# A change to a kernel

A Trainium2 kernel in raw Bass. Each change is traced through the code before it is run; then its result is given, and at the end why.

## The inputs

From the reference program:

~~~python
kernel_name = 'mk_xattn_seq_d1_seqx_r4_a8b0ba'
_drawn_inputs = setup_inputs
def setup_inputs(seed: int=0):
    np.random.seed(seed)
    _w = jnp.asarray
    def _rec_inputs():
        import jax
        import jax.numpy as jnp
        _rk = jax.random.key(seed)
        x = -0.0003929 + 0.9999 * jax.random.normal(jax.random.fold_in(_rk, 1), (1, 2048, 256), jnp.float32)
        _lenS = 2048 - jax.random.randint(jax.random.fold_in(_rk, 7), (1,), 0, max(1, 2048 // 4) + 1, jnp.int32)
        _lenS2 = 1601 - jax.random.randint(jax.random.fold_in(_rk, 8), (1,), 0, max(1, 1601 // 4) + 1, jnp.int32)
        _ctx_1024P = jax.random.normal(jax.random.fold_in(_rk, 11), (1, 16, 256), jnp.float32)
        _ctx_1024c = jax.random.dirichlet(jax.random.fold_in(_rk, 511), 0.3 * jnp.ones((16,), jnp.float32), (1, 1601))
        _ctx_1024t = jnp.einsum('bsk,bkd->bsd', _ctx_1024c, _ctx_1024P)
        _ctx_1024t = _ctx_1024t * jax.lax.rsqrt(jnp.mean(jnp.square(_ctx_1024t)) + 1e-12) * 0.953939
        ctx_1024 = 0.000227908 + 0.99994 * (_ctx_1024t + 0.3 * jax.random.normal(jax.random.fold_in(_rk, 611), (1, 1601, 256), jnp.float32))
        itok_BxS_0_255 = jax.random.randint(jax.random.fold_in(_rk, 12), (1, 2048), 0, 64, jnp.int32)
        return (x, ctx_1024, itok_BxS_0_255)
    x, ctx_1024, itok_BxS_0_255 = _rec_inputs()
    def _L0_xattn_setup():
        import jax, jax.numpy as jnp
        import numpy as np
        import math
        EPS_RMS = 1.1920929e-07
        EPS_DEN = 1e-06
        def rmsnorm(x, gamma):
            ms = jnp.mean(x * x, axis=-1, keepdims=True)
            return x * jax.lax.rsqrt(ms + EPS_RMS) * gamma
        key = jax.random.key(seed)
        ks = jax.random.split(key, 8)
        B, T, K, D = (4, 1024, 64, 256)
        x_tokens = jax.random.normal(ks[0], (B, T, D), dtype=jnp.float32)
        ctx = jax.random.normal(ks[1], (B, K, D), dtype=jnp.float32)
        idx = jnp.sort(jax.random.randint(ks[2], (B, T), 0, K), axis=-1)
        s = 1.0 / math.sqrt(D)
        Wq = jax.random.normal(ks[3], (D, D), dtype=jnp.float32) * s
        Wk = jax.random.normal(ks[4], (D, D), dtype=jnp.float32) * s
        Wv = jax.random.normal(ks[5], (D, D), dtype=jnp.float32) * s
        Wo = jax.random.normal(ks[6], (D, D), dtype=jnp.float32) * s
        return {'x_tokens': x_tokens, 'ctx': ctx, 'ctx_index_per_token': idx, 'gamma_q': jnp.ones((D,), jnp.float32), 'gamma_kv': jnp.ones((D,), jnp.float32), 'Wq': Wq, 'Wk': Wk, 'Wv': Wv, 'Wo': Wo}
    _L0_xattn_all = _L0_xattn_setup()
    _L0_xattn_in = {k: v for k, v in _L0_xattn_all.items() if k in ('gamma_q', 'gamma_kv', 'Wq', 'Wk', 'Wv', 'Wo')}
    del _L0_xattn_all
    return {'x': x, 'ctx_1024': ctx_1024, 'itok_BxS_0_255': itok_BxS_0_255, 'L0_xattn_gamma_q': _L0_xattn_in['gamma_q'], 'L0_xattn_gamma_kv': _L0_xattn_in['gamma_kv'], 'L0_xattn_Wq': _L0_xattn_in['Wq'], 'L0_xattn_Wk': _L0_xattn_in['Wk'], 'L0_xattn_Wv': _L0_xattn_in['Wv'], 'L0_xattn_Wo': _L0_xattn_in['Wo']}
def setup_inputs(seed=0):
    import zlib
    import numpy as np
    out = dict(_drawn_inputs(seed))
    spreads = {'L0_xattn_gamma_q': (1.0, 0.2), 'L0_xattn_gamma_kv': (1.0, 0.2)}
    factors = {}
    for name, (base, spread) in spreads.items():
        noise = np.random.default_rng([zlib.crc32(name.encode()), seed]).standard_normal(out[name].shape)
        drawn = base * np.exp(spread * noise) if base else spread * noise
        out[name] = jnp.asarray(drawn.astype(out[name].dtype))
    for name, factor in factors.items():
        out[name] = (out[name] * factor).astype(out[name].dtype)
    return out
~~~

## The kernel

This version passes the check below. Parts that the changes do not touch are left out, as marked.

~~~python
from contextlib import ExitStack
import numpy as np
import concourse.bass as bass
from concourse import mybir
F32 = mybir.dt.float32
F32R = mybir.dt.float32r
I32 = mybir.dt.int32
ALU = mybir.AluOpType
ACT = mybir.ActivationFunctionType
AX_X = mybir.AxisListType.X
P = 128
EPS_RMS = 1.1920929e-07
EPS_DEN = 1e-06
HEADS = 16
NEIGHBOURS = 3
KEYS = 1601
HALF = P // 2
# ... lines 18 to 20 left out
def local_attention(nc, x, x_t, ctx, ctx_t, index_row, index_cols, wq_t, wkv_t, wo_t, y):
    T, D = x.shape
    HD = D // HEADS
    C = D // P
    PAIR = 2 * P
    PAIRS = T // PAIR
    LAST = PAIRS - 1
    ND = NEIGHBOURS * D
    G = 2 * ND
# ... lines 30 to 39 stand in the diff
        def sem(name):
            return stack.enter_context(nc.semaphore(name))
        wq = sb("wq", [P, C, D])
        wkv = sb("wkv", [P, C, 2 * D])
        wo = sb("wo", [P, C, D])
# ... lines 45 to 51 stand in the diff
        off_centre = sb("off_centre", [P, T // P])
# ... lines 53 to 69 stand in the diff
        bound = sb("bound", [P, T // P])
        onehot = sb("onehot", [P, T], F32R)
        q = sb("q", [P, 2, 2, D])
        prod = sb("prod", [P, G])
# ... lines 74 to 78 left out
        inverse = sb("inverse", [P, 2 * HEADS])
        weight_n = sb("weight_n", [P, 2, NH])
        wv = sb("wv", [P, 2, G])
        part = sb("part", [P, 2, D])
        last_part = sb("last_part", [P, 2, D])
# ... lines 84 to 97 stand in the diff
        far_index = y_sb[:, 0, 1]
        far_start = sb("far_start", [P, 1])
        far_k = sb("far_k", [P, PAIRS, G])
        far_v = sb("far_v", [P, PAIRS, G])
        ps_k = stack.enter_context(nc.psum_tensor("ps_k", [P, G], F32))
# ... lines 103 to 111 stand in the diff
        in_v = sem("in_v")
        in_q = sem("in_q")
        in_o = sem("in_o")
        in_x_t = [sem(f"in_x_t_{part}") for part in range(X_T_PARTS)]
        in_x = [sem(f"in_x_{part}") for part in range(X_PARTS)]
        stored = sem("stored")
# ... lines 118 to 125 stand in the diff
        reach_part_turned = sem("reach_part_turned")
# ... lines 127 to 150 stand in the diff
        k_picked = sem("k_picked")
        v_picked = sem("v_picked")
        multiplied = sem("multiplied")
# ... lines 154 to 176 left out
        far_in = sem("far_in")
# ... lines 178 to 189 left out
        x_t_tiles = x_t.rearrange("(c p) t -> p c t", p=P)
# ... lines 191 to 197 stand in the diff
        BANK = 512
        last_t = [ps_v[:, a * BANK:a * BANK + D].rearrange("p (c t) -> p c t", c=C) for a in range(2)]
        last_y = [ps_v[:, 2 * BANK:2 * BANK + D], ps_k[:, 0:D]]
# ... lines 201 to 215 stand in the diff
        @block.sync
        def _(sp):
            def load_x_t(part):
                at = slice(X_T_CUTS[part] * PAIR, X_T_CUTS[part + 1] * PAIR)
                to = X_T_CUTS[part] % X_T_HELD * PAIR
                sp.dma_start(xt[:, :, to:to + at.stop - at.start], x_t_tiles[:, :, at]).then_inc(in_x_t[part], 16)
            def load_x(part):
                n = T // P // X_PARTS
                sp.dma_start(xs[:, part * n:(part + 1) * n], x_tiles[:, part * n:(part + 1) * n]).then_inc(in_x[part], 16)
# ... lines 225 to 239 stand in the diff
            load_x(2)
            load_x(3)
            sp.wait_ge(beyond_ready, 1)
# ... lines 243 to 251 stand in the diff
                store(p)
            sp.wait_ge(last_finished, 1)
            sp.dma_start(y_tiles[:, 2 * LAST - 2:2 * LAST], xs[:, 2 * LAST - 2:2 * LAST]).then_inc(stored, 16)
            for a in range(2):
                sp.wait_ge(last_finished, a + 2)
                n = 2 * LAST + a
                sp.dma_start(y_tiles[:, n], xs[:, n]).then_inc(stored, 16)
# ... lines 259 to 301 stand in the diff
                    wait_for(act, bound_ready, n)
                    nc.scalar.activation(x_sq[:], xs[:, n], ACT.Square, scale=SQUARE_SCALE,
                                         accum_out=bound[:, n:n + 1]).then_inc(bound_ready, 1)
            def copy_q(p):
                act.wait_ge(q_ready, p + 1)
                wait_for(act, multiplied, p - 1)
                nc.scalar.activation(q[:, p % 2], ps_qy[:], ACT.Copy).then_inc(q_copied, 1)
# ... lines 309 to 312 left out
            def copy_y(p):
# ... lines 314 to 318 left out
                nc.scalar.activation(y_buffer(p), ps_qy[:], ACT.Copy).then_inc(y_copied, 1)
            def weigh(p):
                act.wait_ge(scored, p + 1)
                wait_for(act, weighed, p)
                nc.scalar.activation(positive[:], score[:, p % 2], ACT.Relu).then_inc(clipped, 1)
# ... lines 324 to 332 stand in the diff
                    copy_y(p - 4)
                if p >= 3:
# ... lines 335 to 345 stand in the diff
            copy_turned(LAST - 4)
# ... lines 347 to 353 left out
            for a in range(2):
                act.wait_ge(last_turned, a + 1)
                nc.scalar.activation(o_t[:, LAST % 2, :, a * P:(a + 1) * P], last_t[a], ACT.Copy).then_inc(last_turned_copied, 1)
        @block.vector
# ... lines 358 to 395 stand in the diff
            nc.vector.tensor_reduce(reach_part[:], off_centre[:], AX_X, ALU.max,
                                    apply_absolute_value=True).then_inc(reach_part_ready, 1)
            take_mean(0)
            invert_norm(rescale, 0)
            dve.wait_ge(reach_part_turned, 1)
# ... lines 401 to 417 stand in the diff
                dve.wait_ge(far_cleared, 2)
                dve.wait_ge(far_key_ready, 1)
                dve.wait_ge(k_table["ready"], NEIGHBOURS)
# ... lines 421 to 434 stand in the diff
                                                ALU.mult).then_inc(far_alias_ready, 1)
                        dve.wait_ge(far_alias_ready, (b - 1) * PAIRS + p + 1)
                        nc.vector.scalar_tensor_tensor(out=far_index, in0=pair_index, scalar=KEYS + 1.0,
                                                       in1=far_alias, op0=ALU.min, op1=ALU.add).then_inc(far_index_ready, 1)
# ... lines 439 to 442 left out
                        for far, ps in ((far_k, ps_k), (far_v, ps_v)):
                            at = far[:, bass.ds(p, 1)].rearrange("p a g -> p (a g)")
                            nc.vector.tensor_tensor(at, at, ps[:], ALU.add).then_inc(far_added, 1)
                dve.wait_ge(far_added, 1 + 2 * PAIRS * (BLOCKS - 1))
            def join_far(p):
                with dve.If(is_beyond > 0):
# ... lines 449 to 452 left out
                    if p >= 2:
                        dve.wait_ge(v_picked, p - 1)
                        ps = values_bank(p - 2)
                        nc.vector.tensor_tensor(ps[:], ps[:], far_v[:, p - 2], ALU.add).then_inc(far_v_joined, 1)
                        dve.wait_ge(far_v_joined, p - 1)
            def multiply_keys(p):
                dve.wait_ge(k_picked, p + 1)
                dve.wait_ge(q_copied, p + 1)
                wait_for(dve, scored, p)
                nc.vector.tensor_tensor(prod[:].rearrange(by_pair, a=2, j=NEIGHBOURS),
# ... lines 463 to 468 stand in the diff
                nc.vector.tensor_reduce(score[:, p % 2], prod[:].rearrange("p (n d) -> p n d", d=HD), AX_X,
                                        ALU.add).then_inc(scored, 1)
# ... lines 471 to 494 left out
            def weigh_values(p, first=0, end=2):
# ... lines 496 to 498 left out
                at, n = slice(first * ND, end * ND), (end - first) * NH // 2
                return nc.vector.tensor_tensor(wv[:, p % 2, at].rearrange("p (n d) -> p n d", d=HD),
                                               values_bank(p)[:, at].rearrange("p (n d) -> p n d", d=HD),
                                               weight_n[:, p % 2, first * NH // 2:end * NH // 2].unsqueeze(2).to_broadcast([P, n, HD]),
# ... lines 503 to 509 stand in the diff
                    weigh_values(p - 2).then_inc(v_weighed, 1)
# ... lines 511 to 542 left out
            for a in range(2):
                dve.wait_ge(last_y_ready, a + 1)
                n = 2 * LAST + a
                nc.vector.tensor_tensor(xs[:, n], xs[:, n], last_y[a], ALU.add).then_inc(last_finished, 1)
        @block.gpsimd
# ... lines 548 to 585 stand in the diff
                w = wv[:, p % 2].rearrange(by_pair, a=2, j=NEIGHBOURS)
                nc.gpsimd.tensor_tensor(part[:], w[:, :, 0], w[:, :, 1], ALU.add).then_inc(half_summed, 1)
# ... lines 588 to 590 left out
            def normalise(p):
                pool.wait_ge(inverted, p + 1)
                wait_for(pool, v_weighed, p - 1)
                nc.gpsimd.tensor_tensor(weight_n[:, p % 2].rearrange("p (a j h) -> p a j h", a=2, j=NEIGHBOURS),
                                        weight[:, p % 2].rearrange("p (a j h) -> p a j h", a=2, j=NEIGHBOURS),
                                        inverse[:].rearrange("p (a h) -> p a h", a=2).unsqueeze(2).to_broadcast([P, 2, NEIGHBOURS, HEADS]),
                                        ALU.mult).then_inc(normalised, 1)
            def add_x(p):
# ... lines 599 to 605 stand in the diff
                    normalise(p + 1)
# ... lines 607 to 617 left out
            nc.gpsimd.tensor_tensor(part[:, 1], w[:, 1, 0], w[:, 1, 1], ALU.add).then_inc(half_summed, 1)
            pool.wait_ge(half_summed, LAST + 1)
            nc.gpsimd.tensor_tensor(o[:, (LAST - 1) % 2, 1], part[:, 1], w[:, 1, 2], ALU.add).then_inc(summed, 1)
            for p in (LAST - 4, LAST - 3, LAST - 2):
# ... lines 622 to 668 stand in the diff
                    pe.wait_ge(multiplied, PAIRS)
                else:
                    wait_for(pe, v_weighed, p)
                pick(values_bank(p), onehot[:, p * PAIR:(p + 1) * PAIR], table, 1).then_inc(v_picked, 1)
            def turn(p):
                pe.wait_ge(summed, p + 1)
                wait_for(pe, turned_copied, p)
                for a in range(2):
                    for c in range(C):
                        last = nc.tensor.transpose(ps_t[:, c, a * P:(a + 1) * P], o[:, p % 2, a, c * P:(c + 1) * P], ident[:])
                last.then_inc(turned, 1)
            def project_out_tile(p, a, to):
                for c in range(C):
                    last = nc.tensor.matmul(to, o_t[:, p % 2, c, a * P:(a + 1) * P], wo[:, c],
                                            start=c == 0, stop=c == C - 1)
                return last
            def project_out(p):
# ... lines 686 to 690 left out
                for a in range(2):
                    last = project_out_tile(p, a, ps_qy[:, a])
                last.then_inc(y_ready, 1)
            pe.wait_ge(ones_ready, 1)
            for _ in range(WARM_UPS):
                nc.tensor.matmul(ps_v[:, 0:P], ones[:], ones[:], start=True, stop=True)
            sum_context(0)
            pe.wait_ge(reach_part_ready, 1)
# ... lines 699 to 717 stand in the diff
                        pe.wait_ge(far_added, ((b - 1) * PAIRS + p) * 2 + 1)
                        pick(ps_k, far_onehot, far_table, 0)
# ... lines 720 to 737 stand in the diff
                    pick_values(p - 1)
            project_out(LAST - 5)
            pick_keys(LAST)
# ... lines 741 to 749 left out
            def turn_last(a):
                pe.wait_ge(last_summed, a + 1)
                for c in range(C):
                    last = nc.tensor.transpose(last_t[a][:, c], o[:, LAST % 2, a, c * P:(c + 1) * P], ident[:])
# ... lines 754 to 793 left out
~~~

## The check

Each version is built for the chip and then run in the instruction-level simulator with its race detector on. The run must end, and the outputs must be finite and agree with the reference within bounds. A version can fail by a data race, a semaphore race, a deadlock, NaN or inf, wrong values, a read of memory that it has not written, or a refusal by the build. The simulator fills memory that was never written with NaN and refuses most reads of bytes that still belong to an earlier tile.

## Change 1, to the kernel above

~~~diff
--- before.py
+++ after.py
@@ -30,10 +30,11 @@
     NH = 2 * NEIGHBOURS * HEADS
     BOUND = EPS_DEN * HD
     SQUARE_SCALE = (BOUND / D) ** 0.5
+    ROW = HALF + 2
     X_T_PARTS = 5
     X_T_HELD = 6
     X_PARTS = 4
-    EARLY = 2 * PAIR
+    EARLY = 4 * PAIR
     with ExitStack() as stack:
         def sb(name, shape, dt=F32):
             return stack.enter_context(nc.sbuf_tensor(name, shape, dt))
@@ -45,7 +46,6 @@
         ident = sb("ident", [P, P])
         ones_root = sb("ones_root", [P, 1])
         ones = sb("ones", [P, P])
-        half_ident = sb("half_ident", [P, HALF])
         index_all = sb("index_all", [P, T], I32)
         index_part = sb("index_part", [P, T // P], I32)
         key = sb("key", [P, 1])
@@ -53,17 +53,16 @@
         reach_part = sb("reach_part", [P, 1])
         reach_max = sb("reach_max", [1, 1])
         beyond = sb("beyond", [1, 1], I32)
-        gammas_cx_t = sb("gammas_cx_t", [P, C, 2 + HALF + 2])
+        gammas_cx_t = sb("gammas_cx_t", [P, C, 2 + ROW])
         gq, gkv, cx_t = gammas_cx_t[:, :, 0:1], gammas_cx_t[:, :, 1:2], gammas_cx_t[:, :, 2:]
-        cx_sq = sb("cx_sq", [P, C, HALF + 2])
-        sums = sb("sums", [P, NEIGHBOURS])
+        cx_sq = sb("cx_sq", [P, C, ROW])
+        cx_g = sb("cx_g", [P, C, ROW])
         table = sb("table", [P, 2, ND], F32R)
-        mean_4th = sb("mean_4th", [P, NEIGHBOURS])
-        half_root = sb("half_root", [P, NEIGHBOURS])
-        half_root_inv = sb("half_root_inv", [P, NEIGHBOURS])
-        ratio = sb("ratio", [P, NEIGHBOURS])
-        root = sb("root", [P, NEIGHBOURS])
-        rescale = sb("rescale", [P, NEIGHBOURS])
+        mean_4th = sb("mean_4th", [ROW, 1])
+        half_root = sb("half_root", [ROW, 1])
+        double = sb("double", [ROW, 1])
+        double_inv = sb("double_inv", [ROW, 1])
+        rescale = sb("rescale", [ROW, 1])
         xs = sb("xs", [P, T // P, D])
         xt = sb("xt", [P, C, X_T_HELD * PAIR])
         x_sq = sb("x_sq", [P, D])
@@ -84,14 +83,13 @@
         o = sb("o", [P, 2, 2, D])
         o_t = sb("o_t", [P, 2, C, PAIR])
         y_sb = sb("y_sb", [P, 2, 2, D])
-        scaled_v = wv[:, 1, 0:ND]
-        by_column = "p (c j a v) -> p c j a v"
-        cx_tg = o_t[:].rearrange("p a c t -> p (a c t)")[:, 0:C * NEIGHBOURS * P].rearrange(by_column, c=C, j=NEIGHBOURS, a=2)
-        own_sums = y_sb[:, 1].rearrange("p a d -> p (a d)")[:, 0:NEIGHBOURS * HALF].rearrange("p (j v) -> p j v", j=NEIGHBOURS)
-        far_cx_t = sb("far_cx_t", [P, C, HALF + 2])
-        far_cx_tg = prod[:, 0:C * NEIGHBOURS * P].rearrange(by_column, c=C, j=NEIGHBOURS, a=2)
+        shift = sb("shift", [ROW, 2, NEIGHBOURS, P], F32R)
+        scaled_v = wv[0:ROW, 1, 0:D]
+        rows = sb("rows", [ROW, 2, 2, D], F32R)
+        far_cx_t = sb("far_cx_t", [P, C, ROW])
+        far_cx_g = prod[:, 0:C * ROW].rearrange("p (c v) -> p c v", c=C)
         far_table = sb("far_table", [P, 2, ND], F32R)
-        far_rescale = sb("far_rescale", [P, NEIGHBOURS])
+        far_rescale = sb("far_rescale", [ROW, 1])
         far_key = sb("far_key", [P, 1])
         far_onehot = sb("far_onehot", [P, PAIR], F32R)
         far_alias = y_sb[:, 0, 0]
@@ -103,9 +101,11 @@
         ps_v = stack.enter_context(nc.psum_tensor("ps_v", [P, G], F32))
         ps_qy = stack.enter_context(nc.psum_tensor("ps_qy", [P, 2, D], F32))
         ps_t = stack.enter_context(nc.psum_tensor("ps_t", [P, C, PAIR], F32))
-        key_sums = ps_t[:, 0, 0:HALF + 2]
+        key_sums = ps_t[0:ROW, 1, 0:1]
+        centre = (ps_k[0:ROW, 0:D], ps_t[0:ROW, 0])
         in_index_part = sem("in_index_part")
-        in_cx_t = sem("in_cx_t")
+        in_cx_t = [sem(f"in_cx_t_{c}") for c in range(C)]
+        in_index_first = sem("in_index_first")
         in_index = sem("in_index")
         in_index_rest = sem("in_index_rest")
         in_k = sem("in_k")
@@ -118,8 +118,8 @@
         ones_ready = sem("ones_ready")
         ident_zero = sem("ident_zero")
         ident_ready = sem("ident_ready")
-        half_zero = sem("half_zero")
-        half_ident_ready = sem("half_ident_ready")
+        shift_zero = sem("shift_zero")
+        shift_ready = sem("shift_ready")
         key_ready = sem("key_ready")
         off_centre_ready = sem("off_centre_ready")
         reach_part_ready = sem("reach_part_ready")
@@ -127,24 +127,27 @@
         max_ready = sem("max_ready")
         beyond_ready = sem("beyond_ready")
         wq_ready = sem("wq_ready")
-        cx_tg_ready = sem("cx_tg_ready")
+        cx_g_ready = sem("cx_g_ready")
         cx_squared = sem("cx_squared")
         cx_summed = sem("cx_summed")
-        own_sums_ready = sem("own_sums_ready")
-        sums_ready = sem("sums_ready")
         mean_ready = sem("mean_ready")
         half_root_ready = sem("half_root_ready")
-        half_root_inv_ready = sem("half_root_inv_ready")
-        ratio_ready = sem("ratio_ready")
-        root_ready = sem("root_ready")
+        double_ready = sem("double_ready")
+        double_inv_ready = sem("double_inv_ready")
         rescale_ready = sem("rescale_ready")
-        k_table = dict(projected=sem("k_projected"), rounded=sem("k_rounded"), ready=sem("k_table_ready"))
+        k_table = dict(projected=sem("k_projected"), rounded=sem("k_rounded"), split=sem("k_split"),
+                       shifted=sem("k_shifted"), ready=sem("k_table_ready"))
         scaled_v_ready = sem("scaled_v_ready")
-        v_table = dict(projected=sem("v_projected"), rounded=sem("v_rounded"), ready=sem("v_table_ready"))
-        far_v_table = dict(projected=sem("far_v_projected"), rounded=sem("far_v_rounded"),
-                           ready=sem("far_v_table_ready"))
+        v_table = dict(projected=sem("v_projected"), rounded=sem("v_rounded"), split=sem("v_split"),
+                       shifted=sem("v_shifted"), ready=sem("v_table_ready"))
+        far_v_table = dict(projected=sem("far_v_projected"), rounded=sem("far_v_rounded"), split=sem("far_v_split"),
+                           shifted=sem("far_v_shifted"), ready=sem("far_v_table_ready"))
         onehot_ready = sem("onehot_ready")
         onehot_rest_ready = sem("onehot_rest_ready")
+        first_q_ready = sem("first_q_ready")
+        first_q_copied = sem("first_q_copied")
+        first_k_picked = sem("first_k_picked")
+        first_multiplied = sem("first_multiplied")
         q_ready = sem("q_ready")
         q_copied = sem("q_copied")
         bound_ready = sem("bound_ready")
@@ -191,7 +194,7 @@
         ctx_t_tiles = ctx_t.rearrange("(c p) k -> p c k", p=P)
         wkv_t_tiles = wkv_t.rearrange("(c p) n -> p c n", p=P)
         FAR_LOADS = 16
-        WARM_UPS = 5
+        WARM_UPS = 7
         def wait_for(eng, semaphore, value):
             if not isinstance(value, int) or value > 0:
                 eng.wait_ge(semaphore, value)
@@ -201,15 +204,9 @@
         by_pair = "p (a j d) -> p a j d"
         X_T_CUTS = (0, 1, 2, 4, 6, 8)
         X_T_OF = [part for part in range(X_T_PARTS) for _ in range(X_T_CUTS[part], X_T_CUTS[part + 1])]
-        def key_sums_around():
-            first = key_sums[:, 0:HALF]
-            return bass.AP(tensor=first.tensor, offset=first.offset, ap=[first.ap[0], [1, NEIGHBOURS], [1, HALF]])
-        def around_indices(columns, c):
-            first = columns[:, c, 0:HALF]
-            return bass.AP(tensor=first.tensor, offset=first.offset,
-                           ap=[first.ap[0], [1, NEIGHBOURS], [0, 2], [1, HALF]])
         def y_buffer(p):
             return q[:, (LAST - 1) % 2] if p == LAST - 2 else y_sb[:, p % 2]
+        shifted = [ps_v[:, j * BANK:j * BANK + D] for j in range(NEIGHBOURS)]
         turned_reach = ps_v[0:1, 2 * BANK:2 * BANK + P]
         def values_bank(p):
             return ps_k if p == LAST else ps_v
@@ -225,15 +222,16 @@
             def store(p):
                 sp.wait_ge(finished, p + 1)
                 sp.dma_start(y_tiles[:, 2 * p:2 * p + 2], xs[:, 2 * p:2 * p + 2]).then_inc(stored, 16)
+            sp.dma_start(gammas_cx_t[:, 1], ctx_t_tiles[:, 1, 0:2 + ROW]).then_inc(in_cx_t[1], 16)
             sp.dma_start(wkv[:, :, 0:D], wkv_t_tiles[:, :, 0:D]).then_inc(in_k, 16)
             sp.dma_start(wq[:], wq_t.rearrange("(c p) n -> p c n", p=P)).then_inc(in_q, 16)
             load_x_t(0)
-            sp.dma_start(index_all[:, 0:EARLY], index_row[:, 0:EARLY].broadcast_to([P, EARLY])).then_inc(in_index, 16)
+            sp.dma_start(index_all[:, PAIR:EARLY], index_row[:, PAIR:EARLY].broadcast_to([P, EARLY - PAIR])).then_inc(in_index, 16)
             load_x_t(1)
             sp.dma_start(wkv[:, :, D:2 * D], wkv_t_tiles[:, :, D:2 * D]).then_inc(in_v, 16)
             load_x(0)
+            load_x_t(2)
             sp.dma_start(index_all[:, EARLY:T], index_row[:, EARLY:T].broadcast_to([P, T - EARLY])).then_inc(in_index_rest, 16)
-            load_x_t(2)
             load_x(1)
             sp.dma_start(wo[:], wo_t.rearrange("(c p) n -> p c n", p=P)).then_inc(in_o, 16)
             load_x_t(3)
@@ -243,9 +241,9 @@
             is_beyond = sp.value_load(beyond[0:1, 0:1], min_val=0, max_val=1)
             with sp.If(is_beyond > 0):
                 with sp.Fori(1, BLOCKS) as b:
-                    sp.wait_ge(cx_tg_ready, b * C)
+                    sp.wait_ge(cx_g_ready, b * C)
                     sp.wait_ge(cx_squared, b)
-                    sp.dma_start(far_cx_t[:], ctx_t_tiles[:, :, bass.ds(b * HALF + 2, HALF + 2)]).then_inc(far_in, 16)
+                    sp.dma_start(far_cx_t[:], ctx_t_tiles[:, :, bass.ds(b * HALF + 2, ROW)]).then_inc(far_in, 16)
             sp.wait_ge(q_ready, 2)
             load_x_t(4)
             for p in range(LAST - 1):
@@ -259,43 +257,48 @@
             sp.wait_ge(stored, 16 * (PAIRS + 1))
         @block.scalar
         def _(act):
-            act.dma_start(gammas_cx_t[:], ctx_t_tiles[:, :, 0:2 + HALF + 2]).then_inc(in_cx_t, 16)
+            act.dma_start(gammas_cx_t[:, 0], ctx_t_tiles[:, 0, 0:2 + ROW]).then_inc(in_cx_t[0], 16)
             act.dma_start(index_part[:], index_cols).then_inc(in_index_part, 16)
+            act.dma_start(index_all[:, 0:PAIR], index_row[:, 0:PAIR].broadcast_to([P, PAIR])).then_inc(in_index_first, 16)
             def scale_context(to, columns):
                 for c in range(1, C, 2):
-                    nc.scalar.activation(to[:, c], around_indices(columns, c), ACT.Copy,
-                                         scale=gkv[:, c]).then_inc(cx_tg_ready, 1)
+                    nc.scalar.activation(to[:, c], columns[:, c], ACT.Copy, scale=gkv[:, c]).then_inc(cx_g_ready, 1)
             def square_context(columns, n):
                 wait_for(act, cx_summed, n)
                 nc.scalar.activation(cx_sq[:], columns, ACT.Square).then_inc(cx_squared, 1)
             def row_roots(n):
                 act.wait_ge(mean_ready, n + 1)
                 nc.scalar.activation(half_root[:], mean_4th[:], ACT.Sqrt).then_inc(half_root_ready, 1)
-            def round_table(to, kv, scale, steps, n):
-                ps = (ps_k, ps_v)[kv]
-                for j in range(NEIGHBOURS):
-                    act.wait_ge(steps["projected"], n * 2 + j // 2 + 1)
-                    nc.scalar.activation(to[:, kv, j * D:(j + 1) * D], ps[:, j * D:(j + 1) * D], ACT.Copy,
-                                         scale=scale[:, j:j + 1]).then_inc(steps["rounded"], 1)
+            def round_rows(kv, scale, steps, n):
+                act.wait_ge(steps["projected"], n + 1)
+                nc.scalar.activation(rows[:, kv, 0], centre[kv], ACT.Copy, scale=scale[:]).then_inc(steps["rounded"], 1)
+            def fill_table(to, kv, steps, n, count):
+                for j in range(count):
+                    act.wait_ge(steps["shifted"], n * NEIGHBOURS + j + 1)
+                    nc.scalar.activation(to[:, kv, j * D:(j + 1) * D], shifted[j], ACT.Copy).then_inc(steps["ready"], 1)
             act.wait_ge(ones_ready, 1)
             nc.scalar.activation(ones_root[:], ones[:, 0:1], ACT.Sqrt)
-            act.wait_ge(in_cx_t, 16)
+            for c in range(C):
+                act.wait_ge(in_cx_t[c], 16)
             square_context(cx_t, 0)
-            scale_context(cx_tg, cx_t)
+            scale_context(cx_g, cx_t)
             row_roots(0)
             act.wait_ge(rescale_ready, 1)
-            round_table(table, 0, rescale, k_table, 0)
+            round_rows(0, rescale, k_table, 0)
             act.wait_ge(beyond_ready, 1)
             is_beyond = act.value_load(beyond[0:1, 0:1], min_val=0, max_val=1)
+            fill_table(table, 0, k_table, 0, 2)
             with act.If(is_beyond > 0):
                 with act.Fori(1, BLOCKS) as b:
                     act.wait_ge(far_in, b * FAR_LOADS)
                     square_context(far_cx_t[:], b)
-                    scale_context(far_cx_tg, far_cx_t)
+                    scale_context(far_cx_g, far_cx_t)
                     row_roots(b)
                     act.wait_ge(rescale_ready, b + 1)
-                    round_table(far_table, 0, far_rescale, k_table, b)
-                    round_table(far_table, 1, far_rescale, far_v_table, b - 1)
+                    round_rows(0, far_rescale, k_table, b)
+                    fill_table(far_table, 0, k_table, b, 2)
+                    round_rows(1, far_rescale, far_v_table, b - 1)
+                    fill_table(far_table, 1, far_v_table, b - 1, 2)
             def squares(p):
                 act.wait_ge(in_x[p * X_PARTS // PAIRS], 16)
                 for n in (2 * p, 2 * p + 1):
@@ -324,9 +327,14 @@
                 act.wait_ge(clipped, p + 1)
                 wait_for(act, normalised, p - 1)
                 nc.scalar.activation(weight[:, p % 2], positive[:], ACT.Square).then_inc(weighed, 1)
-            copy_q(0)
+            act.wait_ge(first_q_ready, 1)
+            nc.scalar.activation(q[:, 0, 0], ps_qy[:, 0], ACT.Copy).then_inc(first_q_copied, 1)
+            act.wait_ge(q_ready, 1)
+            nc.scalar.activation(q[:, 0, 1], ps_qy[:, 1], ACT.Copy).then_inc(q_copied, 1)
             squares(0)
             copy_q(1)
+            round_rows(1, rescale, v_table, 0)
+            nc.scalar.activation(scaled_v, centre[1], ACT.Copy, scale=rescale[:]).then_inc(scaled_v_ready, 1)
             squares(1)
             for p in range(LAST - 1):
                 if p >= 4:
@@ -335,11 +343,7 @@
                     copy_turned(p - 3)
                 weigh(p)
                 if p == 0:
-                    round_table(table, 1, rescale, v_table, 0)
-                    for j in range(NEIGHBOURS):
-                        at = slice(j * D, (j + 1) * D)
-                        nc.scalar.activation(scaled_v[HALF:P, at], ps_v[HALF:P, at], ACT.Copy,
-                                             scale=rescale[HALF:P, j:j + 1]).then_inc(scaled_v_ready, 1)
+                    fill_table(table, 1, v_table, 0, NEIGHBOURS)
                 copy_q(p + 2)
                 squares(p + 2)
             copy_y(LAST - 5)
@@ -358,38 +362,29 @@
         def _(dve):
             def scale_context(to, columns):
                 for c in range(0, C, 2):
-                    nc.vector.tensor_scalar(to[:, c], around_indices(columns, c), gkv[:, c], None,
-                                            ALU.mult).then_inc(cx_tg_ready, 1)
+                    nc.vector.tensor_scalar(to[:, c], columns[:, c], gkv[:, c], None, ALU.mult).then_inc(cx_g_ready, 1)
             def take_mean(n):
                 dve.wait_ge(cx_summed, n + 1)
-                if isinstance(n, int):
-                    dve.wait_ge(half_ident_ready, 1)
-                nc.vector.tensor_tensor(own_sums, key_sums_around(),
-                                        half_ident[:].unsqueeze(1).to_broadcast([P, NEIGHBOURS, HALF]),
-                                        ALU.mult).then_inc(own_sums_ready, 1)
-                dve.wait_ge(own_sums_ready, n + 1)
-                nc.vector.tensor_reduce(sums[:], own_sums, AX_X, ALU.add).then_inc(sums_ready, 1)
-                dve.wait_ge(sums_ready, n + 1)
-                nc.vector.tensor_scalar(mean_4th[:], sums[:], 0.25 / D, 0.25 * EPS_RMS, ALU.mult, ALU.add).then_inc(mean_ready, 1)
+                nc.vector.tensor_scalar(mean_4th[:], key_sums, 0.25 / D, 0.25 * EPS_RMS, ALU.mult, ALU.add).then_inc(mean_ready, 1)
             def invert_norm(to, n):
                 dve.wait_ge(half_root_ready, n + 1)
-                nc.vector.reciprocal(half_root_inv[:], half_root[:]).then_inc(half_root_inv_ready, 1)
-                dve.wait_ge(half_root_inv_ready, n + 1)
-                nc.vector.tensor_tensor(ratio[:], mean_4th[:], half_root_inv[:], ALU.mult).then_inc(ratio_ready, 1)
-                dve.wait_ge(ratio_ready, n + 1)
-                nc.vector.tensor_tensor(root[:], half_root[:], ratio[:], ALU.add).then_inc(root_ready, 1)
-                dve.wait_ge(root_ready, n + 1)
-                nc.vector.reciprocal(to[:], root[:]).then_inc(rescale_ready, 1)
-            def fill_table(to, kv, scale, steps, n):
-                ps = (ps_k, ps_v)[kv]
-                for j in range(NEIGHBOURS):
-                    at = slice(j * D, (j + 1) * D)
-                    dve.wait_ge(steps["rounded"], n * NEIGHBOURS + min(j // 2 * 2 + 2, NEIGHBOURS))
-                    nc.vector.scalar_tensor_tensor(out=to[HALF:P, kv, at], in0=ps[HALF:P, at],
-                                                   scalar=scale[HALF:P, j:j + 1], in1=to[HALF:P, kv, at].bitcast(F32),
-                                                   op0=ALU.mult, op1=ALU.subtract).then_inc(steps["ready"], 1)
-            dve.wait_ge(in_cx_t, 16)
-            scale_context(cx_tg, cx_t)
+                nc.vector.scalar_tensor_tensor(out=double[:], in0=half_root[:], scalar=half_root[:], in1=mean_4th[:],
+                                               op0=ALU.mult, op1=ALU.add).then_inc(double_ready, 1)
+                dve.wait_ge(double_ready, n + 1)
+                nc.vector.reciprocal(double_inv[:], double[:]).then_inc(double_inv_ready, 1)
+                dve.wait_ge(double_inv_ready, n + 1)
+                nc.vector.tensor_tensor(to[:], double_inv[:], half_root[:], ALU.mult).then_inc(rescale_ready, 1)
+            def split_rows(kv, scale, steps, n):
+                dve.wait_ge(steps["rounded"], n + 1)
+                nc.vector.scalar_tensor_tensor(out=rows[:, kv, 1], in0=centre[kv], scalar=scale[:],
+                                               in1=rows[:, kv, 0].bitcast(F32), op0=ALU.mult,
+                                               op1=ALU.subtract).then_inc(steps["split"], 1)
+            def fill_table(to, kv, steps, n):
+                dve.wait_ge(steps["shifted"], (n + 1) * NEIGHBOURS)
+                nc.vector.tensor_copy(to[:, kv, 2 * D:3 * D], shifted[2]).then_inc(steps["ready"], 1)
+            nc.vector.memset(shift[:], 0.0).then_inc(shift_zero, 1)
+            dve.wait_ge(in_cx_t[0], 16)
+            scale_context(cx_g, cx_t)
             dve.wait_ge(in_index_part, 16)
             nc.vector.tensor_scalar(off_centre[:], index_part[:], -(HALF - 1) / 2, None, ALU.add).then_inc(off_centre_ready, 1)
             dve.wait_ge(off_centre_ready, 1)
@@ -401,17 +396,19 @@
             nc.vector.tensor_reduce(reach_max[:], turned_reach, AX_X, ALU.max).then_inc(max_ready, 1)
             dve.wait_ge(max_ready, 1)
             nc.vector.tensor_scalar(beyond[:], reach_max[:], float(HALF // 2), None, ALU.is_gt).then_inc(beyond_ready, 1)
-            dve.wait_ge(beyond_ready, 1)
-            is_beyond = dve.value_load(beyond[0:1, 0:1], min_val=0, max_val=1)
             dve.wait_ge(key_ready, 2)
-            dve.wait_ge(in_index, 16)
+            dve.wait_ge(in_index_first, 16)
             nc.vector.tensor_scalar(onehot[:, 0:PAIR], index_all[:, 0:PAIR], key[:, 0:1], None,
                                     ALU.is_equal).then_inc(onehot_ready, 1)
             dve.wait_ge(rescale_ready, 1)
-            fill_table(table, 0, rescale, k_table, 0)
+            split_rows(0, rescale, k_table, 0)
+            dve.wait_ge(beyond_ready, 1)
+            is_beyond = dve.value_load(beyond[0:1, 0:1], min_val=0, max_val=1)
+            fill_table(table, 0, k_table, 0)
             with dve.If(is_beyond > 0):
                 dve.wait_ge(in_index_rest, 16)
                 dve.wait_ge(in_index, 16)
+                dve.wait_ge(in_index_first, 16)
                 nc.vector.memset(far_k[:], 0.0).then_inc(far_cleared, 1)
                 nc.vector.memset(far_v[:], 0.0).then_inc(far_cleared, 1)
                 nc.vector.tensor_copy(far_key[:], key[:]).then_inc(far_key_ready, 1)
@@ -421,14 +418,16 @@
                 nc.vector.memset(far_start[:], 0.0).then_inc(far_added, 1)
                 with dve.Fori(1, BLOCKS) as b:
                     dve.wait_ge(far_in, b * FAR_LOADS)
-                    scale_context(far_cx_tg, far_cx_t)
+                    scale_context(far_cx_g, far_cx_t)
                     nc.vector.tensor_scalar(far_key[:], far_key[:], float(HALF), None, ALU.add).then_inc(far_key_ready, 1)
                     dve.wait_ge(far_key_ready, b + 1)
                     take_mean(b)
                     invert_norm(far_rescale, b)
                     dve.wait_ge(rescale_ready, b + 1)
-                    fill_table(far_table, 0, far_rescale, k_table, b)
-                    fill_table(far_table, 1, far_rescale, far_v_table, b - 1)
+                    split_rows(0, far_rescale, k_table, b)
+                    fill_table(far_table, 0, k_table, b)
+                    split_rows(1, far_rescale, far_v_table, b - 1)
+                    fill_table(far_table, 1, far_v_table, b - 1)
                     with dve.Fori(0, PAIRS) as p:
                         pair_index = index_all[:, bass.ds(p * PAIR, PAIR)]
                         nc.vector.tensor_scalar(far_alias, pair_index, -1.0, ALIAS + 1.0, ALU.is_equal,
@@ -463,6 +462,11 @@
                                         ps_k[:].rearrange(by_pair, a=2, j=NEIGHBOURS),
                                         q[:, p % 2].unsqueeze(2).to_broadcast([P, 2, NEIGHBOURS, D]),
                                         ALU.mult).then_inc(multiplied, 1)
+            def multiply_first(a):
+                at = slice(a * ND, (a + 1) * ND)
+                return nc.vector.tensor_tensor(prod[:, at].rearrange("p (j d) -> p j d", j=NEIGHBOURS),
+                                               ps_k[:, at].rearrange("p (j d) -> p j d", j=NEIGHBOURS),
+                                               q[:, 0, a].unsqueeze(1).to_broadcast([P, NEIGHBOURS, D]), ALU.mult)
             def sum_heads(p):
                 dve.wait_ge(multiplied, p + 1)
                 wait_for(dve, clipped, p - 1)
@@ -503,7 +507,16 @@
                                                ALU.mult)
             for p in range(PAIRS):
                 join_far(p)
-                multiply_keys(p)
+                if p == 0:
+                    dve.wait_ge(first_k_picked, 1)
+                    dve.wait_ge(first_q_copied, 1)
+                    multiply_first(0).then_inc(first_multiplied, 1)
+                    dve.wait_ge(k_picked, 1)
+                    dve.wait_ge(q_copied, 1)
+                    multiply_first(1).then_inc(multiplied, 1)
+                    dve.wait_ge(first_multiplied, 1)
+                else:
+                    multiply_keys(p)
                 if p >= 1:
                     sum_weights(p - 1)
                 if p == LAST:
@@ -548,38 +561,39 @@
         def _(pool):
             nc.gpsimd.memset(ones[:], 1.0).then_inc(ones_ready, 1)
             nc.gpsimd.memset(ident[:], 0.0).then_inc(ident_zero, 1)
-            nc.gpsimd.memset(half_ident[:], 0.0).then_inc(half_zero, 1)
             pool.wait_ge(ident_zero, 1)
             nc.gpsimd.affine_select(out=ident[:], in_=ident[:], compare_op=ALU.not_equal, fill=1.0, base=0,
                                     pattern=[[-1, P]], channel_multiplier=1).then_inc(ident_ready, 1)
-            for a in range(2):
-                pool.wait_ge(half_zero, a + 1)
-                nc.gpsimd.affine_select(out=half_ident[:], in_=half_ident[:], compare_op=ALU.not_equal, fill=1.0,
-                                        base=-a * HALF, pattern=[[-1, HALF]],
-                                        channel_multiplier=1).then_inc((half_zero, half_ident_ready)[a], 1)
-            pool.wait_ge(half_ident_ready, 1)
+            pool.wait_ge(shift_zero, 1)
+            for s in range(2):
+                at = shift[0:ROW, s, :, s * HALF:(s + 1) * HALF]
+                nc.gpsimd.affine_select(out=at, in_=at, compare_op=ALU.not_equal, fill=1.0, base=0,
+                                        pattern=[[-1, NEIGHBOURS], [-1, HALF]],
+                                        channel_multiplier=1).then_inc(shift_ready, 1)
+            pool.wait_ge(shift_ready, 2)
             nc.gpsimd.iota(key[0:HALF], [[0, 1]], base=0, channel_multiplier=1,
                            allow_small_or_imprecise_dtypes=True).then_inc(key_ready, 1)
             pool.wait_ge(key_ready, 1)
             nc.gpsimd.iota(key[HALF:P], [[0, 1]], base=0, channel_multiplier=1,
                            allow_small_or_imprecise_dtypes=True).then_inc(key_ready, 1)
             pool.wait_ge(key_ready, 2)
-            pool.wait_ge(in_cx_t, 16)
+            for c in range(C):
+                pool.wait_ge(in_cx_t[c], 16)
             pool.wait_ge(in_q, 16)
             for c in range(C):
                 nc.gpsimd.tensor_scalar(wq[:, c], wq[:, c], gq[:, c], 1.0, ALU.mult, ALU.mult).then_inc(wq_ready, 1)
             pool.wait_ge(in_index, 16)
-            nc.gpsimd.tensor_scalar(onehot[:, PAIR:EARLY], index_all[:, PAIR:EARLY], key[:, 0:1], None,
-                                    ALU.is_equal).then_inc(onehot_rest_ready, 1)
+            for at in (slice(PAIR, 2 * PAIR), slice(2 * PAIR, EARLY)):
+                nc.gpsimd.tensor_scalar(onehot[:, at], index_all[:, at], key[:, 0:1], None,
+                                        ALU.is_equal).then_inc(onehot_rest_ready, 1)
+            pool.wait_ge(onehot_rest_ready, 2)
+            pool.wait_ge(v_table["rounded"], 1)
+            pool.wait_ge(scaled_v_ready, 1)
+            nc.gpsimd.tensor_tensor(rows[:, 1, 1], scaled_v, rows[:, 1, 0].bitcast(F32), ALU.subtract).then_inc(v_table["split"], 1)
+            pool.wait_ge(v_table["split"], 1)
             pool.wait_ge(in_index_rest, 16)
             nc.gpsimd.tensor_scalar(onehot[:, EARLY:T], index_all[:, EARLY:T], key[:, 0:1], None,
                                     ALU.is_equal).then_inc(onehot_rest_ready, 1)
-            pool.wait_ge(onehot_rest_ready, 2)
-            for j in range(NEIGHBOURS):
-                at = slice(j * D, (j + 1) * D)
-                pool.wait_ge(scaled_v_ready, j + 1)
-                nc.gpsimd.tensor_tensor(table[HALF:P, 1, at], scaled_v[HALF:P, at],
-                                        table[HALF:P, 1, at].bitcast(F32), ALU.subtract).then_inc(v_table["ready"], 1)
             def sum_neighbours(p):
                 pool.wait_ge(v_weighed, p + 1)
                 wait_for(pool, summed, p)
@@ -599,7 +613,6 @@
                 pool.wait_ge(y_copied, p + 1)
                 nc.gpsimd.tensor_tensor(xs[:, 2 * p:2 * p + 2], xs[:, 2 * p:2 * p + 2], y_buffer(p),
                                         ALU.add).then_inc(finished, 1)
-            pool.wait_ge(v_table["ready"], NEIGHBOURS)
             normalise(0)
             for p in range(LAST - 1):
                 if p + 1 < LAST - 1:
@@ -622,47 +635,49 @@
                 add_x(p)
         @block.tensor
         def _(pe):
-            def project_context(columns, kv, steps):
-                ps = (ps_k, ps_v)[kv]
+            def project_rows(columns, kv, steps):
+                for c in range(C):
+                    last = nc.tensor.matmul(centre[kv], columns[:, c], wkv[:, c, kv * D:(kv + 1) * D],
+                                            start=c == 0, stop=c == C - 1)
+                last.then_inc(steps["projected"], 1)
+            def shift_rows(kv, steps, n):
+                pe.wait_ge(steps["rounded"], n + 1)
+                pe.wait_ge(steps["split"], n + 1)
                 for j in range(NEIGHBOURS):
-                    for c in range(C):
-                        rows = columns[:, c, j].rearrange("p a v -> p (a v)")
-                        last = nc.tensor.matmul(ps[:, j * D:(j + 1) * D], rows, wkv[:, c, kv * D:(kv + 1) * D],
-                                                start=c == 0, stop=c == C - 1)
-                    if j > 0:
-                        last.then_inc(steps["projected"], 1)
+                    for s in range(2):
+                        last = nc.tensor.matmul(shifted[j], shift[0:ROW, s, j], rows[:, kv, s], start=s == 0, stop=s == 1)
+                    last.then_inc(steps["shifted"], 1)
             def sum_context(n):
                 pe.wait_ge(cx_squared, n + 1)
                 for c in range(C):
-                    last = nc.tensor.matmul(key_sums, ones[:], cx_sq[:, c], start=c == 0, stop=c == C - 1)
+                    last = nc.tensor.matmul(key_sums, cx_sq[:, c], ones[:, 0:1], start=c == 0, stop=c == C - 1)
                 last.then_inc(cx_summed, 1)
-            def pick(ps, onehots, rows, kv):
-                for a in range(2):
-                    at = a * ND
-                    while at < (a + 1) * ND:
-                        end = min((a + 1) * ND, (at // BANK + 1) * BANK)
-                        last = nc.tensor.matmul(ps[:, at:end], onehots[:, a * P:(a + 1) * P],
-                                                rows[:, kv, at - a * ND:end - a * ND], start=True, stop=True)
-                        at = end
+            def pick_tile(ps, onehots, rows_of, kv, a):
+                at = a * ND
+                while at < (a + 1) * ND:
+                    end = min((a + 1) * ND, (at // BANK + 1) * BANK)
+                    last = nc.tensor.matmul(ps[:, at:end], onehots[:, a * P:(a + 1) * P],
+                                            rows_of[:, kv, at - a * ND:end - a * ND], start=True, stop=True)
+                    at = end
+                return last
+            def pick(ps, onehots, rows_of, kv):
+                pick_tile(ps, onehots, rows_of, kv, 0)
+                return pick_tile(ps, onehots, rows_of, kv, 1)
+            def project_q_tile(p, a):
+                at = p % X_T_HELD * PAIR
+                for c in range(C):
+                    last = nc.tensor.matmul(ps_qy[:, a], xt[:, c, at + a * P:at + (a + 1) * P], wq[:, c],
+                                            start=c == 0, stop=c == C - 1)
                 return last
             def project_q(p):
                 pe.wait_ge(in_x_t[X_T_OF[p]], 16)
-                if p == 0:
-                    pe.wait_ge(wq_ready, C)
-                wait_for(pe, q_copied, p)
+                pe.wait_ge(q_copied, p)
                 wait_for(pe, y_copied, p - 5)
-                at = p % X_T_HELD * PAIR
-                for a in range(2):
-                    for c in range(C):
-                        last = nc.tensor.matmul(ps_qy[:, a], xt[:, c, at + a * P:at + (a + 1) * P], wq[:, c],
-                                                start=c == 0, stop=c == C - 1)
-                last.then_inc(q_ready, 1)
+                project_q_tile(p, 0)
+                project_q_tile(p, 1).then_inc(q_ready, 1)
             def pick_keys(p):
-                if p == 0:
-                    pe.wait_ge(onehot_ready, 1)
-                else:
-                    pe.wait_ge(onehot_rest_ready, 1 if p * PAIR < EARLY else 2)
-                wait_for(pe, multiplied, p)
+                pe.wait_ge(onehot_rest_ready, 1 if p < 2 else 2 if p * PAIR < EARLY else 3)
+                pe.wait_ge(multiplied, p)
                 pick(ps_k, onehot[:, p * PAIR:(p + 1) * PAIR], table, 0).then_inc(k_picked, 1)
             def pick_values(p):
                 if p == LAST:
@@ -699,19 +714,28 @@
             pe.wait_ge(ident_ready, 1)
             nc.tensor.transpose(turned_reach, reach_part[:], ident[:]).then_inc(reach_part_turned, 1)
             pe.wait_ge(in_k, 16)
-            pe.wait_ge(cx_tg_ready, C)
-            project_context(cx_tg, 0, k_table)
-            project_q(0)
+            pe.wait_ge(cx_g_ready, C)
+            project_rows(cx_g, 0, k_table)
             pe.wait_ge(beyond_ready, 1)
             is_beyond = pe.value_load(beyond[0:1, 0:1], min_val=0, max_val=1)
+            pe.wait_ge(shift_ready, 2)
+            pe.wait_ge(max_ready, 1)
+            shift_rows(0, k_table, 0)
+            pe.wait_ge(in_x_t[X_T_OF[0]], 16)
+            pe.wait_ge(wq_ready, C)
+            project_q_tile(0, 0).then_inc(first_q_ready, 1)
             with pe.If(is_beyond > 0):
                 pe.wait_ge(in_v, 16)
                 with pe.Fori(1, BLOCKS) as b:
                     pe.wait_ge(far_added, (b - 1) * (2 * PAIRS) + 1)
+                    pe.wait_ge(k_table["ready"], b * NEIGHBOURS)
                     sum_context(b)
-                    pe.wait_ge(cx_tg_ready, (b + 1) * C)
-                    project_context(far_cx_tg, 0, k_table)
-                    project_context(far_cx_tg, 1, far_v_table)
+                    pe.wait_ge(cx_g_ready, (b + 1) * C)
+                    project_rows(far_cx_g, 0, k_table)
+                    project_rows(far_cx_g, 1, far_v_table)
+                    shift_rows(0, k_table, b)
+                    pe.wait_ge(k_table["ready"], (b + 1) * NEIGHBOURS)
+                    shift_rows(1, far_v_table, b - 1)
                     with pe.Fori(0, PAIRS) as p:
                         pe.wait_ge(far_v_table["ready"], b * NEIGHBOURS)
                         pe.wait_ge(far_onehot_ready, (b - 1) * PAIRS + p + 1)
@@ -720,18 +744,22 @@
                         pick(ps_v, far_onehot, far_table, 1).then_inc(far_picked, 1)
                 pe.wait_ge(far_added, 1 + 2 * PAIRS * (BLOCKS - 1))
             pe.wait_ge(k_table["ready"], NEIGHBOURS)
-            pick_keys(0)
+            pe.wait_ge(onehot_ready, 1)
+            pick_tile(ps_k, onehot, table, 0, 0).then_inc(first_k_picked, 1)
+            project_q_tile(0, 1).then_inc(q_ready, 1)
+            pick_tile(ps_k, onehot, table, 0, 1).then_inc(k_picked, 1)
             project_q(1)
+            pe.wait_ge(in_v, 16)
+            project_rows(cx_g, 1, v_table)
             for p in range(LAST - 1):
                 if p >= 4:
                     project_out(p - 4)
                 pick_keys(p + 1)
-                if p == 0:
-                    pe.wait_ge(in_v, 16)
-                    project_context(cx_tg, 1, v_table)
                 if p >= 3:
                     turn(p - 3)
                 project_q(p + 2)
+                if p == 0:
+                    shift_rows(1, v_table, 0)
                 if p == 1:
                     pe.wait_ge(v_table["ready"], NEIGHBOURS)
                 if p >= 1:
~~~

### Trace

1. The diff in order.
   - Constants: `ROW` = 66, `EARLY` = 1024.
   - SBUF: `half_ident`, `sums`, `half_root_inv`, `ratio`, `root` go. `cx_g`, `double`, `double_inv`, `shift` and `rows` come, and the norm tiles become [66, 1].
   - PSUM views: `key_sums` = `ps_t[0:66, 1, 0:1]`, `centre` in `ps_k` and `ps_t`, `shifted[j]` in `ps_v`.
   - Semaphores: `in_cx_t` per c, `in_index_first`, `shift_*`, `split`, `shifted`, `first_q_ready`, `first_q_copied`, `first_k_picked`, `first_multiplied`.
   - SP and ACT queues: the loads are split and reordered.
   - ACT: `round_rows`, `fill_table`, pair 0's q copied in halves, V rounding moved earlier.
   - DVE: shorter norm chain, `split_rows`, `fill_table`, `multiply_first`.
   - Pool: builds `shift`, two early one-hot slices, V split.
   - PE: `project_rows`, `shift_rows`, pair 0 tile by tile, V projection moved.

2. Bank map. `ps_k` and `ps_v` are [128, 1536] fp32, three 512-column banks each. `ps_qy` is 2 × 256 = 512 columns, one bank. `ps_t` is 2 × 256, one bank. That is 3+3+1+1 = 8 banks.

3. Do the inputs arrive before use? DVE waits `in_cx_t[0]` and touches only c=0, whose gammas are in the same slice `gammas_cx_t[:, 0]`. ACT and Pool wait for both. Index 0:256 is under `in_index_first`, 256:1024 under `in_index`, the rest under `in_index_rest`. `pick_keys` waits for 1 at p=1, 2 at p=2 and 3, 3 from p=4. Pool increments in the order 256:512, 512:1024, 1024:2048, so these counts match.

4. Is `shift` right? The select fills 1 where p − j − v = 0 in columns s*64+v. Output row v is `rows[v+j]` of s=0 (rounded), and row 64+v is the same row of s=1 (residual). The memset covers the other columns, `shift_zero` orders it before Pool, and PE waits `shift_ready` 2. The table has the old layout.

5. Is the norm right? With h = sqrt(m/4) and q = m/4, `double` = h² + q, and `rescale` = h/(h²+q), the former 1/(h+q/h). `key_sums` puts column v's sum on partition v, where `rows` needs its scale. Values agree.

6. K table. PE projects into bank 0 of `ps_k`. ACT rounds, then DVE splits after `rounded` 1. PE shifts into three separate banks of `ps_v` after `rounded`, `split` and `max_ready` (which frees `turned_reach` in bank 2). ACT reads banks 0 and 1, DVE bank 2. `ready` totals 2 + 1 = 3, and the wait is for the whole total. No ambiguity.

7. V table. ACT rounds and fills `scaled_v` from `ps_t`. Pool splits after both. PE shifts at p=0 after `split`, ACT fills three slices, and `pick_values(0)` at p=1 waits for 3. `scaled_v` lies in `wv[:, 1]`; its next writer, `weigh_values(1)`, follows the picks and so Pool's read. Could this deadlock? PE needs `q_copied` 2 before the shift, and ACT's `copy_q(1)` comes earlier on its queue. Pool's wait for `rounded` stands ahead of only the one-hots from 1024 on, not needed for pair 1. No cycle.

8. Pair 0, q halves. PE issues `project_q_tile(0, 0).then_inc(first_q_ready, 1)`, waits `k_table["ready"]` 3 and `onehot_ready`, then `pick_tile(... 0)`, then `project_q_tile(0, 1)`. ACT issues `nc.scalar.activation(q[:, 0, 0], ps_qy[:, 0], ...)` after `first_q_ready`. Can ACT read `ps_qy[:, 0]` while PE writes `ps_qy[:, 1]`? The columns 0:256 and 256:512 are disjoint, but step 2 puts them in one bank on the same partitions. The Trainium skill's PSUM page states that a TensorE write and a ScalarE read in one bank and quadrant collide even on disjoint columns. PE's last wait on ACT is for `fill_table`, queued before this copy. `first_q_copied` is awaited only by DVE. Nothing orders the pair.

9. Pair 0, key halves. `pick_tile(a=0)` writes columns 0:512 and 512:768; `pick_tile(a=1)` writes 768:1024 and 1024:1536. DVE starts `multiply_first(0)` on `ps_k[:, 0:768]` after `first_k_picked` and `first_q_copied`, touching banks 0 and 1. PE's next writes are `project_q_tile(0, 1)` and the a=1 pick, whose 768:1024 piece is in bank 1. PE waits for neither `first_multiplied` nor anything else after DVE's read. This is a second unordered pair, TensorE write against VectorE read in bank 1. The replaced code only counted `projected` once each bank was complete (`if j > 0`), and it made DVE wait for both ACT roundings of a bank.

10. Far loop. `project_rows(far_cx_g, 1, ...)` writes the `ps_t` bank after `sum_context(b)` without a wait for `mean_ready`, while `take_mean(b)` may read `key_sums` there. The branch is guarded by `is_beyond`. Indices lie in 0..63, so the reach is at most 31.5, not above 32, and it is not taken on these inputs.

11. Legality. K=66 operands start at partition 0, fp32r `rows` and `shift` are written as F32R, and GpSimd reads no PSUM. Nothing is plainly refused.

12. Weighing. Arithmetic, counts and progress hold up. Steps 8 and 9 leave same-bank accesses by two engines with no semaphore between them, on the path that always runs. The q copy against the second q tile comes first, and the DVE read against the a=1 pick follows closely. The forecast is a PSUM bank conflict; the doubt is whether actual timing or detector granularity lets disjoint columns through.

Verdict before the run: it fails with a data race (chance of passing: 17 in 100).

### Result

The version was refused by the build.

~~~text
AssertionError: ran out of SBUF while allocating tensor far_v (dt.float32[128, 8, 1536]); need 49152B, have 43136B (base=186208, top=229344)
  line 819, in kernel: local_attention(nc, y=y, **args)
  line 99, in local_attention: far_v = sb("far_v", [P, PAIRS, G])
  line 40, in sb: return stack.enter_context(nc.sbuf_tensor(name, shape, dt))
~~~

## Trying a fix

`far_v` needs 49152 B per partition and 43136 B are left, so 6016 B are missing. The trace counted PSUM banks but no SBUF. The change adds `shift` (2·3·128·4 = 3072 B), `rows` (2·2·256·4 = 4096 B) and `cx_g` (528 B), and frees little more than `half_ident` (256 B). The lines `shift = sb(...)` and `rows = sb(...)` set it off; moving only one is too little, both give 7168 B. F32R storage that is still idle suits them. `rows` is 1024 columns, exactly `onehot[:, EARLY:T]`, which Pool fills late. `shift` is 768 columns, exactly `table[:, 1]`, filled from the V shift. Both writers must then wait until PE has finished all V shifts, `v_table["shifted"]` at 3.

~~~diff
--- before.py
+++ after.py
@@ -84,7 +84,7 @@
         o_t = sb("o_t", [P, 2, C, PAIR])
         y_sb = sb("y_sb", [P, 2, 2, D])
-        shift = sb("shift", [ROW, 2, NEIGHBOURS, P], F32R)
+        shift = table[0:ROW, 1].rearrange("p (s j v) -> p s j v", s=2, j=NEIGHBOURS)
         scaled_v = wv[0:ROW, 1, 0:D]
-        rows = sb("rows", [ROW, 2, 2, D], F32R)
+        rows = onehot[0:ROW, EARLY:T].rearrange("p (k s d) -> p k s d", k=2, s=2)
         far_cx_t = sb("far_cx_t", [P, C, ROW])
         far_cx_g = prod[:, 0:C * ROW].rearrange("p (c v) -> p c v", c=C)
@@ -344,4 +344,5 @@
                 weigh(p)
                 if p == 0:
+                    act.wait_ge(v_table["shifted"], NEIGHBOURS)
                     fill_table(table, 1, v_table, 0, NEIGHBOURS)
                 copy_q(p + 2)
@@ -592,4 +593,5 @@
             nc.gpsimd.tensor_tensor(rows[:, 1, 1], scaled_v, rows[:, 1, 0].bitcast(F32), ALU.subtract).then_inc(v_table["split"], 1)
             pool.wait_ge(v_table["split"], 1)
+            pool.wait_ge(v_table["shifted"], NEIGHBOURS)
             pool.wait_ge(in_index_rest, 16)
             nc.gpsimd.tensor_scalar(onehot[:, EARLY:T], index_all[:, EARLY:T], key[:, 0:1], None,
~~~

The 7168 B given back exceed the 6016 B missing. PE reaches the V shifts after `pick_keys(1)` and `project_q(2)`, which need neither the late one-hots nor `normalise(0)`, so the new waits close no cycle. The far loop touches neither borrowed region otherwise. The main risk is what the refusal hid: the unordered same-bank accesses of steps 8 and 9, which the race detector has not yet judged. A view refused by a build check is a smaller risk. Chance of passing: 42 in 100.

The patched version was refused by the build.

~~~text
AssertionError: memset: ap has dtype dt.float32r, which MEMSET cannot write (the compiler back end fails NEFF generation with NCC_IXCG864, an ISA check); memset a float32 bitcast of the access pattern instead, ap.bitcast(dt.float32), which fills it with the constant's float32 bits (a float32r matmul truncates the low 12 mantissa bits of whatever the tile holds)
  line 821, in kernel: local_attention(nc, y=y, **args)
  line 362, in local_attention: @block.vector
  line 386, in _: nc.vector.memset(shift[:], 0.0).then_inc(shift_zero, 1)
~~~

### A second try, on top of the first

The first fault is gone: allocation passes, and a fault it hid shows. The message names `memset(shift[:], 0.0)`: its pattern is float32r, which MEMSET cannot write. The change caused this by declaring `shift` F32R and clearing it directly; the view kept that dtype, and trace step 11 took it as legal. The `affine_select` calls run in place on that same dtype. This repair drafts the 0/1 matrix in F32, as `ident` is built, and converts it by an op known here to write F32R, Pool's `tensor_scalar`. `wv[:, 0]` is idle until `weigh_values(0)` and holds the 768 columns. Three waits also close the same-bank gaps of steps 8, 9 and 10: `first_q_copied`, `first_multiplied`, `mean_ready`.

~~~diff
--- before.py
+++ after.py
@@ -85,4 +85,5 @@
         y_sb = sb("y_sb", [P, 2, 2, D])
         shift = table[0:ROW, 1].rearrange("p (s j v) -> p s j v", s=2, j=NEIGHBOURS)
+        shift_draft = wv[0:ROW, 0, 0:ND].rearrange("p (s j v) -> p s j v", s=2, j=NEIGHBOURS)
         scaled_v = wv[0:ROW, 1, 0:D]
         rows = onehot[0:ROW, EARLY:T].rearrange("p (k s d) -> p k s d", k=2, s=2)
@@ -384,5 +385,5 @@
                 dve.wait_ge(steps["shifted"], (n + 1) * NEIGHBOURS)
                 nc.vector.tensor_copy(to[:, kv, 2 * D:3 * D], shifted[2]).then_inc(steps["ready"], 1)
-            nc.vector.memset(shift[:], 0.0).then_inc(shift_zero, 1)
+            nc.vector.memset(wv[0:ROW, 0, 0:ND], 0.0).then_inc(shift_zero, 1)
             dve.wait_ge(in_cx_t[0], 16)
             scale_context(cx_g, cx_t)
@@ -568,8 +569,11 @@
             pool.wait_ge(shift_zero, 1)
             for s in range(2):
-                at = shift[0:ROW, s, :, s * HALF:(s + 1) * HALF]
+                at = shift_draft[:, s, :, s * HALF:(s + 1) * HALF]
                 nc.gpsimd.affine_select(out=at, in_=at, compare_op=ALU.not_equal, fill=1.0, base=0,
                                         pattern=[[-1, NEIGHBOURS], [-1, HALF]],
-                                        channel_multiplier=1).then_inc(shift_ready, 1)
+                                        channel_multiplier=1).then_inc(shift_zero, 1)
+            pool.wait_ge(shift_zero, 3)
+            for s in range(2):
+                nc.gpsimd.tensor_scalar(shift[:, s], shift_draft[:, s], 1.0, None, ALU.mult).then_inc(shift_ready, 1)
             pool.wait_ge(shift_ready, 2)
             nc.gpsimd.iota(key[0:HALF], [[0, 1]], base=0, channel_multiplier=1,
@@ -735,4 +739,5 @@
                     pe.wait_ge(cx_g_ready, (b + 1) * C)
                     project_rows(far_cx_g, 0, k_table)
+                    pe.wait_ge(mean_ready, b + 1)
                     project_rows(far_cx_g, 1, far_v_table)
                     shift_rows(0, k_table, b)
@@ -749,5 +754,7 @@
             pe.wait_ge(onehot_ready, 1)
             pick_tile(ps_k, onehot, table, 0, 0).then_inc(first_k_picked, 1)
+            pe.wait_ge(first_q_copied, 1)
             project_q_tile(0, 1).then_inc(q_ready, 1)
+            pe.wait_ge(first_multiplied, 1)
             pick_tile(ps_k, onehot, table, 0, 1).then_inc(k_picked, 1)
             project_q(1)
~~~

MEMSET and both selects now see F32, and both F32R writes use a form the one-hots already use. `shift_zero` reaches 3 (one from DVE, two from Pool) and `shift_ready` still reaches 2. The draft's next writer follows the values pick, hence the shifts. Where the `is_beyond` branch is not taken, as on these inputs, ACT and DVE reach the newly awaited steps without needing PE's second tiles, so no cycle arises. Left are a fault in lines not printed, and a build check on the new views or on the K=66 matmuls. Chance of passing: 66 in 100.

The patched version passed the check.

The run confirms that the patched version builds and meets the check; it was not run on a chip. The patch cures both refusals. No run tested the three PE waits alone, and the `mean_ready` one stands in a branch not taken. That `wv[:, 0]` is idle so long rests partly on left-out lines. Given up is pair 0's overlap of copy and multiply with PE's second tiles. Also, the first two V table fills and Pool's late one-hots now wait for all three V shifts.

## Why change 1 failed

The deciding rule is SBUF capacity. The Trainium skill's SBUF page gives about 208 KiB usable per partition once the 16 KiB DMA scratch is taken off. Before the change only slack protected the last allocation, likely about 1.4 kB.

The second rule comes from the build: MEMSET cannot write a float32r pattern and has to be given a float32 one. No F32R memset stands in the printed lines of the earlier kernel.

On a chip. The build refuses this version, so no program exists and nothing reaches a chip.

The trace in hindsight. No step summed SBUF. Step 1 listed the new tiles, step 2 added up only the PSUM banks, and step 11 closed with "Nothing is plainly refused", assuming space. Rounded up to 32 B, the printed tiles ahead of `far_v` take about 167.5 kB. With `far_v` that is about 216.7 kB, against about 212,800 B (about 208 KiB), even before the score and weight tiles in the left-out lines. The sum was decisive from the printed code.

Step 11 also passed over `nc.vector.memset(shift[:], 0.0)` on an F32R pattern. The first try's run showed that the build refuses it.

The same-bank pairs of steps 8 and 9 were never run without a wait: both earlier versions were refused by the build, and the patched version orders them by `first_q_copied` and `first_multiplied`. The pair of step 10 is ordered there by `mean_ready`. What the check would have said of them is therefore not shown.

Step 7 said that Pool's wait for `rounded` stands ahead of only the one-hots from 1024 on. It also stands ahead of `normalise(0)` and all later Pool work; the V rounding needs none of that work, so the finding of no cycle stands. The verdict was right that the version fails, but wrong about how: it named a data race, and the build refused the kernel first.

To carry over. When a change adds SBUF tiles to a kernel, add up the per-partition bytes of all tiles that are allocated together, tiles of fewer partitions at full row size, against the usable 208 KiB before tracing any ordering. Then test each new tile's dtype against every op that writes it.
